# A change to a kernel

A Trainium2 kernel in raw Bass. Each change is traced through the code before it is run; then its result is given, and at the end why.

## The inputs

The reference program's inputs, by name, type and shape:

~~~text
x: float32 [4, 512, 128]
ctx_1024: float32 [4, 77, 128]
mask_BxS2_if1: int32 [4, 77]
mask_BxSxS2_ik1: int32 [4, 512, 77]
mask_Bx1xSxS2_ik1: int32 [4, 1, 512, 77]
L0_xattn_W: float32 [128, 128]
L0_xattn_diagonal: float32 [128]
L0_ffn_w_gate: float32 [128, 8]
L0_ffn_b_gate: float32 [8]
L0_ffn_W1: float32 [8, 128, 512]
L0_ffn_b1: float32 [8, 512]
L0_ffn_W2: float32 [8, 512, 128]
L0_ffn_b2: float32 [8, 128]
L1_xattn_wq: float32 [128, 128]
L1_xattn_bq: float32 [128]
L1_xattn_wk: float32 [128, 128]
L1_xattn_bk: float32 [128]
L1_xattn_wv: float32 [128, 128]
L1_xattn_bv: float32 [128]
L1_xattn_wo: float32 [128, 128]
L1_xattn_bo: float32 [128]
L1_ffn_w_gate: float32 [384, 128]
L1_ffn_w_up: float32 [384, 128]
L1_ffn_w_down: float32 [128, 384]
L2_xattn_w_q: float32 [128, 1024]
L2_xattn_w_k: float32 [128, 1024]
L2_xattn_w_v: float32 [128, 1024]
L2_xattn_w_0: float32 [1024, 128]
L2_xattn_gamma: float32 [128]
L2_xattn_beta: float32 [128]
L2_ffn_router_w: float32 [8, 128]
L2_ffn_w1: float32 [8, 128, 512]
L2_ffn_w2: float32 [8, 512, 128]
L3_xattn_W_out: float32 [128, 128]
L3_xattn_b_out: float32 [128]
L3_ffn_gate_w: float32 [8, 128]
L3_ffn_w1: float32 [8, 512, 128]
L3_ffn_w2: float32 [8, 128, 512]
L3_ffn_w3: float32 [8, 512, 128]
~~~

## The kernel

This version passes the check below. Parts that the changes do not touch are left out, as marked.

~~~python
from contextlib import ExitStack
import numpy as np
import concourse.bass as bass
from concourse import mybir
F32 = mybir.dt.float32
BF16 = mybir.dt.bfloat16
I32 = mybir.dt.int32
U32 = mybir.dt.uint32
ALU = mybir.AluOpType
ACT = mybir.ActivationFunctionType
AX = mybir.AxisListType
RED = bass.bass_isa.ReduceOp
P = 128
D = 128
B, S, J = 4, 512, 77
N = B * S
NT = N // P
TB = NT // B
BANK = 512
H = 16
HD = D // H
HJ = H * J
QH = H // 4
QJ = QH * J
E = 8
F = 512
FC = F // P
# ... lines 28 to 41 stand in the diff
    pass
def ge(eng, sem, value):
    if not (isinstance(value, int) and value <= 0):
        eng.wait_ge(sem, value)
class Chain:
    def __init__(self, sem):
        self.sem, self.n = sem, 0
    def __call__(self, ins):
        ins.then_inc(self.sem, 1)
        self.n = self.n + 1
        return self.n
    def wait(self, eng):
        ge(eng, self.sem, self.n)
class Fetch:
    def __init__(self, sem):
        self.sem, self.n = sem, 0
    def __call__(self, ins):
        ins.then_inc(self.sem, 16)
# ... lines 60 to 71 stand in the diff
                m.dve(dve.bn_stats(m.stats[:, i, :], m.x[:, i, :]))
            m.dve.wait(dve)
            for i in range(NT):
                m.dve(dve.bn_aggr(m.mv[:, i, :], m.stats[:, i, :]))
            m.dve.wait(dve)
# ... lines 77 to 79 left out
            m.dve.wait(dve)
            m.dve(dve.scalar_tensor_tensor(m.nmr[:, :], m.mv[:, :, 0], -1.0, m.rstd[:, :], ALU.mult, ALU.mult))
            m.dve.wait(dve)
# ... lines 83 to 85 left out
            for q in (1, 3):
                dve.wait_ge(m.ln_turned, 4 * k + q + 1)
                dve.tensor_copy(m.xnT[:, q * BANK:(q + 1) * BANK], m.ps[q][:, :]).then_inc(m.ln_copied, 1)
        @block.scalar
# ... lines 90 to 100 stand in the diff
                if i % 4 == 3:
                    ins.then_inc(m.ln_turned, 1)
def load(nc, m, a):
    with nc.Block() as block:
        @block.sync
        def _(sp):
            sp.dma_start(m.x[:, :, :], a["x"].rearrange("b (i p) d -> p (b i) d", p=P)).then_inc(m.loaded, 16)
            sp.dma_start(m.ident[:, :], a["ident"]).then_inc(m.loaded, 16)
            sp.dma_start(m.ctxT[:, :, :], a["ctxT"]).then_inc(m.loaded, 16)
            for r in range(3):
                sp.dma_start(m.ctxT3[:, :, r * J:(r + 1) * J], a["ctxT"]).then_inc(m.loaded, 16)
            for name, tile in m.given.items():
                sp.dma_start(tile[:, :], a[name]).then_inc(m.loaded, 16)
            sp.wait_ge(m.loaded, 16 * (6 + len(m.given)))
        @block.vector
        def _(dve):
            m.dve(dve.memset(m.ones1[:, :], 1.0))
            dve.wait_ge(m.loaded, 16 * (6 + len(m.given)))
            for name in m.narrow:
# ... lines 120 to 126 stand in the diff
    maski = sb("a0_maski", [1, B * J], I32)
    qT = sb("a0_qT", [P, N])
    pr = sb("a0_pr", [P, B, TB, J])
    prT = sb("a0_prT", [J, N])
    mx = sb("a0_mx", [P, B, TB])
    rden = sb("a0_rden", [P, NT])
    ctx_loaded, k_ready, k_done, bias_done, q_ready, q_done, s_ready, sub_done, exp_done, t_ready, t_done, o_ready, x_done = (
        sem("a0_" + n) for n in ("ctx_loaded", "k_ready", "k_done", "bias_done", "q_ready", "q_done", "s_ready", "sub_done",
                                 "exp_done", "t_ready", "t_done", "o_ready", "x_done"))
    with nc.Block() as block:
        @block.sync
        def _(sp):
            sp.dma_start(ctxv[:, :, 0:D], a["ctx"].rearrange("b j d -> j b d")).then_inc(ctx_loaded, 16)
            sp.dma_start(maski[:, :], a["mask0"].rearrange("b j -> (b j)").unsqueeze(0)).then_inc(ctx_loaded, 16)
        @block.tensor
        def _(pe):
            pe.matmul(m.ps[7][:, 0:B * J], m.w0T[:, :], m.ctxT[:, :, :], start=True, stop=True).then_inc(k_ready, 1)
            for s in range(B + 3):
                if s < B:
                    ge(pe, q_done, s - 1)
                    pe.matmul(m.ps[s % 2][:, :], m.w0T[:, :], m.xnT[:, s * S:(s + 1) * S],
                              start=True, stop=True).then_inc(q_ready, 1)
                if 1 <= s <= B:
                    b = s - 1
                    pe.wait_ge(q_done, b + 1)
                    if b == 0:
                        pe.wait_ge(k_done, 1)
# ... lines 154 to 159 left out
                    ins.then_inc(s_ready, 1)
                if 2 <= s <= B + 1:
                    b = s - 2
                    pe.wait_ge(exp_done, b + 1)
# ... lines 164 to 166 left out
                    ins.then_inc(t_ready, 1)
                if 3 <= s:
                    b = s - 3
                    pe.wait_ge(t_done, b + 1)
# ... lines 171 to 179 left out
        def _(dve):
# ... lines 181 to 187 left out
            for s in range(B + 3):
# ... lines 189 to 191 left out
                if 1 <= s <= B:
# ... lines 193 to 197 left out
                    dve.tensor_tensor(pr[:, b, :, :], sc, mx[:, b, :].unsqueeze(2).broadcast_to([P, TB, J]),
                                      ALU.subtract).then_inc(sub_done, 1)
                if 3 <= s:
# ... lines 201 to 205 left out
                    m.dve.wait(dve)
# ... lines 207 to 211 left out
                    m.dve.wait(dve)
                    dve.sem_inc(x_done, 1)
        @block.scalar
        def _(act):
            for s in range(1, B + 2):
                if s <= B:
                    b = s - 1
                    act.wait_ge(sub_done, b + 1)
                    act.activation(pr[:, b, :, :], pr[:, b, :, :], ACT.Exp).then_inc(exp_done, 1)
                if s >= 2:
                    b = s - 2
                    act.wait_ge(t_ready, b + 1)
                    act.copy(prT[:, b * S:(b + 1) * S], m.ps[(4, 7)[b % 2]][0:J, :]).then_inc(t_done, 1)
def moe(nc, m, a, sem, sb, name, blocks, topk, cap, biased, gated, act_fn, x_stage):
# ... lines 226 to 235 left out
    def loads(sp):
        for n, t in weights:
# ... lines 238 to 244 stand in the diff
        sem(f"{name}_{n}") for n in (
        "logits_ready", "shifted", "exped", "sel_ready", "rank_ready", "slots_known", "index_ready", "index_done",
        "table_ready", "xn_out", "xT_ready", "xT_done", "h_ready", "h_act", "h_done", "hT_ready", "hT_done",
        "y_ready", "y_done", "gnow_done", "snow_done", "pool_pass"))
    x_in, scattered = ([sem(f"{name}_{n}{sl}") for sl in range(U)] for n in ("x_in", "scattered"))
    back_in = [sem(f"{name}_back_in{q}") for q in range(B)]
    bt = lambda ap: ap.unsqueeze(1).broadcast_to([P, NT, E])
    be = lambda ap: ap.unsqueeze(2).broadcast_to([P, NT, E])
    wt = [sb(f"{name}_wt{i}", [P, NT]) for i in range(k)]
    btabi = sb(name + "_btabi", [1, G], I32)
    gidx = sb(name + "_gidx", [P, G], U32)
    sidx = sb(name + "_sidx", [P, G], U32)
    pairs_in, pairs_out = a["pairs_in"][0:Q * P, :], a[f"{name}_pairs_out"]
    with ExitStack() as inner:
        tp = lambda n, shape, dt=F32: inner.enter_context(nc.sbuf_tensor(f"{name}_{n}", shape, dt))
        lg, l2 = tp("lg", [P, NT, E]), tp("l2", [P, NT, E])
# ... lines 261 to 277 left out
        with nc.Block() as block:
            @block.sync
            def _(sp):
                for j in range(k):
                    sp.dma_start(pairs_in[j * N:(j + 1) * N, :].rearrange("(i p) d -> p i d", p=P), m.xn[:, :, :]).then_inc(xn_out, 16)
                sp.wait_ge(xn_out, 16 * k)
            @block.tensor
            def _(pe):
                for i in range(NT):
                    ins = pe.matmul(m.ps[0][:, i * E:(i + 1) * E], m.xnT[:, i * P:(i + 1) * P], m.small[name + "_router"][:, :],
                                    start=True, stop=True)
                ins.then_inc(logits_ready, 1)
                pe.wait_ge(sel_ready, 1)
                pe.matmul(m.ps[1][:, 0:P], m.tri[:, :], sel[:, :, :], start=True, stop=True)
                pe.matmul(m.ps[2][:, 0:P], m.onesb[:, :], sel[:, :, :], start=True, stop=True).then_inc(rank_ready, 1)
                for q in range(Q):
                    pe.wait_ge(slots_known, q // NT + 1)
                    ins = pe.matmul(m.ps[3][:, 0:2 * G], rowhot[:, q, :], code[:, q, :, :], start=(q == 0), stop=(q == Q - 1))
                ins.then_inc(index_ready, 1)
            @block.scalar
            def _(act):
                act.wait_ge(shifted, 1)
                sl = tuple([slice(None)] * len(dif.shape))
                act.activation(ex[sl], dif[sl], ACT.Exp).then_inc(exped, 1)
            @block.vector
            def _(dve):
# ... lines 304 to 365 left out
                for j in range(k):
                    own = slice(j * NT, (j + 1) * NT)
                    each = lambda t, n: t.unsqueeze(2).broadcast_to([P, NT, n])
                    row = lambda t, n: t.unsqueeze(1).broadcast_to([P, NT, n])
# ... lines 370 to 408 left out
    with nc.Block() as block:
# ... lines 410 to 503 left out
        def _(dve):
            def body(n, sl):
# ... lines 506 to 530 left out
                if (at := back(n, sl, 3)):
# ... lines 532 to 535 left out
                    dve.wait_ge(y_ready, g + 1)
                    ge(dve, scattered[ss], 16 * nn)
                    if biased:
                        dve.tensor_tensor(yb[:, ss, :], m.ps[7][:, 0:D],
                                          b2[:, bass.ds(e, 1), :].rearrange("p e d -> p (e d)"), ALU.add).then_inc(y_done, 1)
# ... lines 541 to 544 left out
    with nc.Block() as block:
        @block.sync
        def _(sp):
            for q in scattered:
                sp.wait_ge(q, 16 * IT)
            rows = pairs_out.rearrange("(q p) d -> p q d", p=P)
            for b in range(B):
                for j in range(k):
                    tiles = slice(j * NT + b * TB, j * NT + (b + 1) * TB)
                    sp.dma_start(got[:, tiles, :], rows[:, tiles, :]).then_inc(back_in[b], 16)
        @block.vector
        def _(dve):
            if x_stage:
                m.dve(dve.tensor_tensor(m.x[:, :, :], m.x[:, :, :], m.xn[:, :, :], ALU.add))
                m.dve.wait(dve)
            for b in range(B):
                dve.wait_ge(back_in[b], 16 * k)
                for j in range(k):
                    for i in range(b * TB, (b + 1) * TB):
# ... lines 564 to 614 stand in the diff
    with eng.Fori(1, B) as b:
# ... lines 616 to 619 left out
def due(b, t, by):
    while t < by:
        b, t = b - 1, t + TB
    if isinstance(b, int) and not 0 <= b < B:
# ... lines 624 to 641 stand in the diff
    prT = sb(name + "_prT", [P, 2, NC * P])
    mx = sb(name + "_mx", [P, 2, H])
    rden = sb(name + "_rden", [P, 2, H])
    o = sb(name + "_o", [P, 2, D])
    oT = sb(name + "_oT", [P, 2, P])
    if masked:
        maski = sb(name + "_maski", [P, NT, J], I32)
# ... lines 649 to 682 stand in the diff
                    ge(pe, sub_done, i)
                    for r in range(4):
                        ins = pe.matmul(scores[r], qT[:, t * P:(t + 1) * P],
                                        kb[:, bass.ds(at[0], 1), r * QH:(r + 1) * QH, :].rearrange("p b h j -> p (b h j)"),
                                        start=True, stop=not masked)
                    if masked:
                        for r in range(4):
# ... lines 690 to 695 stand in the diff
                    ge(pe, x_done, i)
                    pe.transpose(OB[:, 0:P], o[:, at[1] % 2, :], m.ident[:, :]).then_inc(oT_ready, 1)
                if (at := due(b, t, 2)):
                    i = at[0] * TB + at[1]
# ... lines 700 to 753 stand in the diff
                    dve.wait_ge(pv_ready, i + 1)
                    dve.reciprocal(rden[:, at[1] % 2, :], pv[:, :, HD]).then_inc(rden_done, 1)
                    dve.wait_ge(rden_done, i + 1)
                    dve.tensor_tensor(o[:, at[1] % 2, :].rearrange("p (h e) -> p h e", e=HD), pv[:, :, 0:HD],
                                      rden[:, at[1] % 2, :].unsqueeze(2).broadcast_to([P, H, HD]), ALU.mult).then_inc(o_done, 1)
                if (at := due(b, t, 3)):
                    i = at[0] * TB + at[1]
                    dve.wait_ge(y_ready, i + 1)
                    xi = m.x[:, bass.ds(i, 1), :].rearrange("p i d -> p (i d)")
                    dve.tensor_tensor(xi, xi, OB[:, P:P + D], ALU.add).then_inc(x_done, 1)
            rotate(dve, body, 3)
# ... lines 765 to 796 stand in the diff
    G = sb("a2_G", [P, B, H, J])
    vwf = sb("a2_vwf", [P, B, NC, D])
    y = sb("a2_y", [P, NT, D])
    (w_in, mask_in, k_ready, k_done, g_ready, g_done, mm_ready, mm_done, vw_ready, vw_done, vw_back, q_done,
     s_ready, mask_applied, max_done, sub_done, exp_done, sum_done, rden_done, norm_done, t_ready, t_done,
     pv_ready, y_done, pool_pass, var_done, std_done) = (
        sem("a2_" + n) for n in (
        "w_in", "mask_in", "k_ready", "k_done", "g_ready", "g_done", "mm_ready", "mm_done", "vw_ready", "vw_done",
        "vw_back", "q_done", "s_ready", "mask_applied", "max_done", "sub_done", "exp_done", "sum_done",
        "rden_done", "norm_done", "t_ready", "t_done", "pv_ready", "y_done", "pool_pass", "var_done",
        "std_done"))
    vw_out = [sem(f"a2_vw_out{n}") for n in range(4)]
    m01 = sb("a2_m01", [P, NT, J])
    with ExitStack() as inner:
        tmp = lambda n, shape: inner.enter_context(nc.sbuf_tensor("a2_" + n, shape, F32))
        k2T, M, vw = tmp("k2T", [P, PAIRS, B * J]), tmp("M", [P, H * D]), tmp("vw", [J, B, H * D // 2])
        VH = H * D // 2 // BANK
        with nc.Block() as block:
            @block.sync
            def _(sp):
                for t, src in ((wk, a["a2_wk"]), (wqT, a["a2_wqT"]), (wvT, a["a2_wvT"]), (w0, a["a2_w0"])):
# ... lines 818 to 820 left out
                sp.dma_start(maski[:, :, :], a["mask2"].rearrange("b (i p) j -> p (b i) j", p=P)).then_inc(mask_in, 16)
# ... lines 822 to 828 left out
                rows = a["vw"].rearrange("b h j d -> b (h j) d")
                for b in range(B):
                    full = HJ // P
                    sp.dma_start(vwf[:, b, 0:full, :], rows[b, 0:full * P, :].rearrange("(c p) d -> p c d", p=P)).then_inc(vw_back, 16)
                    sp.dma_start(vwf[0:HJ - full * P, b, full, :], rows[b, full * P:, :]).then_inc(vw_back, 16)
                sp.wait_ge(vw_back, 16 * 2 * B)
            def g_pair(pe, c):
                pe.wait_ge(k_done, c + 1)
                ge(pe, g_done, 2 * c)
                for r in range(2):
                    rows = slice(KH * r, KH * r + KH)
                    pe.matmul(m.ps[2 + r][:, 0:B * J], wqT[rows, c, :], k2T[rows, c, :], start=True, stop=True).then_inc(g_ready, 1)
            @block.tensor
            def _(pe):
                pe.wait_ge(w_in, 96)
                for c in range(PAIRS):
                    ge(pe, k_done, c - 1)
                    pe.matmul(m.ps[c % 2][:, 0:B * J], wk[:, c, :], m.ctxT[:, :, :], start=True, stop=True).then_inc(k_ready, 1)
# ... lines 847 to 849 left out
                for c in range(PAIRS):
                    ge(pe, mm_done, 2 * (c - 1))
                    for r in range(2):
                        rows = slice(KH * r, KH * r + KH)
# ... lines 854 to 876 left out
            def _(act):
                for h in range(H):
                    act.wait_ge(g_ready, h + 1)
                    act.copy(G[:, :, h, :], m.ps[2 + h % 2][:, 0:B * J].rearrange("p (b j) -> p b j", b=B)).then_inc(g_done, 1)
                for n in range(B * 2 * VH):
                    half, q = n // VH, n % VH
                    act.wait_ge(vw_ready, n + 1)
                    if q == 0:
                        ge(act, vw_out[half % 4], 16 * (half // 4))
                    act.copy(vw[:, half % 4, q * BANK:(q + 1) * BANK], m.ps[n % 2][0:J, :]).then_inc(vw_done, 1)
    qT = sb("a2_qT", [P, S])
    SLOTS = 4
    pr = sb("a2_pr", [P, SLOTS, HJ])
    prT = sb("a2_prT", [P, 2, NC * P])
    mx, sm, rden = (sb("a2_" + n, [P, SLOTS, H]) for n in ("mx", "sm", "rden"))
    scores = [m.ps[i][:, 0:QJ] for i in range(4)]
    PV = m.ps[6]
    hj = lambda ap: ap.rearrange("p (h j) -> p h j", h=H)
    wide = lambda ap: ap.unsqueeze(2).broadcast_to([P, H, J])
    with nc.Block() as block:
        @block.gpsimd
        def _(pool):
            def body(b, t):
                if t == 0 and not (isinstance(b, int) and b == B):
                    ge(pool, s_ready, TB * b)
                    pool.sem_inc(pool_pass, 1)
                    pool.tensor_copy(qT[:, :], m.xnT[:, bass.ds(b * S, S)]).then_inc(q_done, 1)
                if (at := due(b, t, 1)):
                    i = at[0] * TB + at[1]
                    pool.wait_ge(rden_done, i + 1)
                    p = hj(pr[:, at[1], :])
                    pool.tensor_tensor(p, p, wide(rden[:, at[1], :]), ALU.mult).then_inc(norm_done, 1)
            rotate(pool, body, 1)
# ... lines 910 to 971 left out
        def _(act):
            def body(b, t):
# ... lines 974 to 977 left out
                if (at := due(b, t, 2)):
                    i = at[0] * TB + at[1]
                    for g, group in enumerate(GROUPS):
# ... lines 981 to 983 left out
                        bank = m.ps[4 + (NG * at[1] + g) % 2]
                        at0 = P * group[0]
                        if len(group) * P + at0 > HJ:
                            c = CHUNKS[group[-1]]
                            full = len(group) - 1
                            act.copy(prT[:, at[1] % 2, at0:at0 + full * P], bank[:, 0:full * P])
                            act.copy(prT[0:c.width, at[1] % 2, at0 + full * P:at0 + full * P + P],
                                     bank[0:c.width, full * P:full * P + P]).then_inc(t_done, 1)
                        else:
                            act.copy(prT[:, at[1] % 2, at0:at0 + len(group) * P], bank[:, 0:len(group) * P]).then_inc(t_done, 1)
            rotate(act, body, 2)
    with nc.Block() as block:
        @block.vector
        def _(dve):
            for i in range(NT):
                m.dve(dve.bn_stats(m.stats[:, i, :], y[:, i, :]))
            m.dve.wait(dve)
            for i in range(NT):
                m.dve(dve.bn_aggr(m.mv[:, i, :], m.stats[:, i, :]))
            m.dve.wait(dve)
# ... lines 1004 to 1006 left out
            m.dve.wait(dve)
            m.dve(dve.reciprocal(m.rstd[:, :], m.std[:, :]))
            m.dve.wait(dve)
            m.dve(dve.scalar_tensor_tensor(m.nmr[:, :], m.mv[:, :, 0], -1.0, m.rstd[:, :], ALU.mult, ALU.mult))
            m.dve.wait(dve)
            for i in range(NT):
                m.dve(dve.tensor_scalar(y[:, i, :], y[:, i, :], m.rstd[:, i:i + 1], m.nmr[:, i:i + 1], ALU.mult, ALU.add))
            m.dve.wait(dve)
            rows = lambda v: v[:, :].unsqueeze(1).broadcast_to([P, NT, D])
            m.dve(dve.tensor_tensor(y[:, :, :], y[:, :, :], rows(gamma), ALU.mult))
            m.dve(dve.tensor_tensor(m.x[:, :, :], m.x[:, :, :], rows(beta), ALU.add))
            m.dve.wait(dve)
            m.dve(dve.tensor_tensor(m.x[:, :, :], m.x[:, :, :], y[:, :, :], ALU.add))
            m.dve.wait(dve)
        @block.scalar
        def _(act):
            act.wait_ge(var_done, 1)
            act.activation(m.std[:, :], m.var[:, :], ACT.Sqrt).then_inc(std_done, 1)
HID = 384
HC = HID // P
# ... lines 1027 to 1033 stand in the diff
    ws, winv = sb("f1_ws", [P, NBLK]), sb("f1_winv", [P, NBLK])
    up, gate, sig = (sb("f1_" + n, [P, HC, N]) for n in ("up", "gate", "sig"))
    (w_in, w_done, wT_ready, wT_done, most_ready, most_done, xq_done, mm_ready, mm_done, up_scaled, gate_done,
     sig_done, up_done, o_done, down_ready, x_done, scale_ready) = (
        sem("f1_" + n) for n in (
        "w_in", "w_done", "wT_ready", "wT_done", "most_ready", "most_done", "xq_done", "mm_ready", "mm_done",
        "up_scaled", "gate_done", "sig_done", "up_done", "o_done", "down_ready", "x_done", "scale_ready"))
    XQ, UP, GATE, G2, OUT = range(5)
    part = sb("f1_part", [P, 5, 12])
    most, over, sc, inv = (sb("f1_" + n, [P, 5]) for n in ("most", "over", "sc", "inv"))
    scug = sb("f1_scug", [P, 1])
    col = lambda t, q: t[:, q:q + 1]
    with nc.Block() as block:
        @block.sync
        def _(sp):
            sp.dma_start(w[:, 0:HC, :], a["f1_up"]).then_inc(w_in, 16)
            sp.dma_start(w[:, HC:2 * HC, :], a["f1_gate"]).then_inc(w_in, 16)
            sp.dma_start(w[:, 2 * HC:3 * HC, :], a["f1_down"]).then_inc(w_in, 16)
        @block.gpsimd
        def _(pool):
            for n, (q, count) in enumerate(((XQ, 1), (UP, 2), (G2, 1), (OUT, 1))):
                pool.wait_ge(most_ready, n + 1)
                pool.partition_all_reduce(over[:, q:q + count], most[:, q:q + count], P, RED.max).then_inc(most_done, 1)
                if n == 1:
                    pool.wait_ge(up_scaled, 1)
                    for c in range(HC):
                        pool.tensor_scalar(up[:, c, :], up[:, c, :], col(inv, UP), MAGIC, ALU.mult, ALU.add).then_inc(up_done, 1)
        @block.tensor
        def _(pe):
# ... lines 1063 to 1068 left out
            for n in range(8 * HC):
                q, mat = n // (2 * HC), n % (2 * HC)
                ge(pe, mm_done, n - 7)
                pe.matmul(m.ps[n % 8][:, :], wT[:, mat, :], m.xnT[:, q * BANK:(q + 1) * BANK], start=True, stop=True).then_inc(mm_ready, 1)
            pe.wait_ge(mm_done, 8 * HC)
            for i in range(NT):
                if i % 4 == 0:
                    pe.wait_ge(o_done, i // 4 + 1)
# ... lines 1077 to 1082 left out
        def _(act):
            for n in range(8 * HC):
                q, mat = n // (2 * HC), n % (2 * HC)
                act.wait_ge(mm_ready, n + 1)
                act.copy((up, gate)[mat // HC][:, mat % HC, q * BANK:(q + 1) * BANK], m.ps[n % 8][:, :]).then_inc(mm_done, 1)
            for c in range(HC):
                act.wait_ge(gate_done, c + 1)
                act.activation(sig[:, c, :], gate[:, c, :], ACT.Sigmoid).then_inc(sig_done, 1)
# ... lines 1091 to 1156 left out
def build(nc, a, upto=8):
    with ExitStack() as ctx:
        def sem(name):
            return ctx.enter_context(nc.semaphore(name))
        def sb(name, shape, dt=F32):
            return ctx.enter_context(nc.sbuf_tensor(name, shape, dt))
        m = Machine()
        m.all_banks = ctx.enter_context(nc.psum_tensor("banks", [P, 8, BANK], F32))
        m.ps = [m.all_banks[:, i, :] for i in range(8)]
        m.x, m.xn = sb("x", [P, NT, D]), sb("xn", [P, NT, D])
        m.xnT = sb("xnT", [P, N])
        m.ident = sb("ident", [P, P])
        m.ctxT = sb("ctxT", [P, B, J])
        m.ctxT3 = sb("ctxT3", [P, B, 3 * J])
        m.ones1 = sb("ones1", [1, P])
        m.stats, m.mv = sb("stats", [P, NT, 6]), sb("mv", [P, NT, 2])
        m.var, m.std, m.rstd, m.nmr = (sb(n, [P, NT]) for n in ("var", "std", "rstd", "nmr"))
        m.small = {n: sb("c_" + n, list(shape), dt) for n, (shape, dt) in SMALL.items()}
# ... lines 1175 to 1178 left out
        m.dve = Chain(sem("dve_chain"))
        m.ln_var, m.ln_std, m.ln_xn, m.ln_turned, m.ln_copied = (sem("ln_" + n) for n in ("var", "std", "xn", "turned", "copied"))
        m.loaded = sem("loaded")
        m.fetch = Fetch(sem("fetched"))
        zeroed, stored = sem("zeroed"), sem("stored")
# ... lines 1184 to 1188 left out
        with nc.Block() as block:
            @block.gpsimd
            def _(pool):
                pool.memset(zero[:, :], 0.0).then_inc(zeroed, 1)
            @block.sync
            def _(sp):
                sp.wait_ge(zeroed, 1)
# ... lines 1196 to 1201 stand in the diff
                own.append(nc.alloc_semaphore(name=name))
# ... lines 1203 to 1215 stand in the diff
                sp.dma_start(a["out"].rearrange("b (i p) d -> p (b i) d", p=P), m.x[:, :, :]).then_inc(stored, 16)
                sp.wait_ge(stored, 32)
GMAX = 40
SMALL = dict(
# ... lines 1220 to 1226 stand in the diff
    restart=((P, E * NT), F32), one8=((P, E), F32),
)
STAGES = [
    (attention0, {}),
    (moe, dict(name="m0", blocks=24, topk=1, cap=0, biased=True, gated=False, act_fn=None, x_stage=False)),
    (attention8, dict(name="a1", scale=HD ** -0.5, projected=True, masked=False)),
# ... lines 1233 to 1238 left out
def arrays(v):
    c = np.ascontiguousarray
    ctx = np.asarray(v["ctx_1024"])
    rows = lambda w, n: c(np.broadcast_to(w, (n,) + w.shape))
    chunked = lambda w: c(w.reshape(w.shape[0], FC, P, D).transpose(0, 2, 1, 3).reshape(w.shape[0], P, FC * D))
    pairs = lambda w: w.reshape(PAIRS, P, D).transpose(1, 0, 2)
    def vmask():
        k = np.zeros((P, NC, CH), np.float32)
        for n, ch in enumerate(CHUNKS):
# ... lines 1248 to 1250 left out
    def split3(value):
        parts, rest = [], np.float32(value)
        for _ in range(3):
            parts.append((np.array([rest]).view(np.uint32) & 0xffff0000).view(np.float32)[0])
            rest = np.float32(rest - parts[-1])
        return np.broadcast_to(np.array(parts, np.float32)[:, None], (3, QJ))
    o = dict(
        x=v["x"], ctx=ctx, ctxT=c(ctx.transpose(2, 0, 1)), mask0=v["mask_BxS2_if1"],
        w0T=c(v["L0_xattn_W"].T), diag0=c(v["L0_xattn_diagonal"].reshape(P, 1)),
        m0_router=v["L0_ffn_w_gate"], m0_rbias=rows(v["L0_ffn_b_gate"], P),
        m0_w1=v["L0_ffn_W1"], m0_w2=chunked(v["L0_ffn_W2"]),
        m0_b1=c(np.broadcast_to(v["L0_ffn_b1"][:, None, :], (E, P, F))),
# ... lines 1263 to 1270 stand in the diff
        f1_up=v["L1_ffn_w_up"].reshape(HC, P, D).transpose(1, 0, 2), f1_gate=v["L1_ffn_w_gate"].reshape(HC, P, D).transpose(1, 0, 2),
# ... lines 1272 to 1275 left out
        vmask=vmask(), qmask=(np.arange(P)[:, None] // HD == np.arange(H)).astype(np.float32),
        identb=np.eye(P, dtype=np.float32), ones3=np.ones((3, P), np.float32), neps=split3(-EPS2),
        ident=np.eye(P, dtype=np.float32), tri=np.triu(np.ones((P, P), np.float32), 1), onesb=np.ones((P, P), np.float32),
# ... lines 1279 to 1284 left out
def kernel(**inputs):
# ... lines 1286 to 1292 left out
    a["vw"] = nc.dram_tensor("value_rows", (B, H, J, D), F32, kind="Internal").ap()
# ... lines 1294 to 1299 left out
~~~

## The check

Each version is built for the chip and then run in the instruction-level simulator with its race detector on. The run must end, and the outputs must be finite and agree with the reference within bounds. A version can fail by a data race, a semaphore race, a deadlock, NaN or inf, wrong values, a read of memory that it has not written, or a refusal by the build. The simulator fills memory that was never written with NaN and refuses most reads of bytes that still belong to an earlier tile.

## Change 1, to the kernel above

~~~diff
--- before.py
+++ after.py
@@ -28,14 +28,13 @@
 LN_EPS = 1e-5
 MASKED = -1e20
 MAGIC = 1.5 * 2.0 ** 23
+CH = (P - 2) // J + 2
 class Chunk:
     def __init__(self, at):
         self.at, self.width = at, min(P, HJ - at)
-        self.row, self.h0 = at % J, at // J
-        self.heads = (at + self.width - 1) // J - self.h0 + 1
+        self.row, self.h0 = at % J, min(at // J, H - CH)
 CHUNKS = [Chunk(at) for at in range(0, HJ, P)]
 NC = len(CHUNKS)
-CH = max(c.heads for c in CHUNKS)
 GROUPS = [range(g, min(g + 4, NC)) for g in range(0, NC, 4)]
 NG = len(GROUPS)
 class Machine:
@@ -60,12 +59,18 @@
         self.n = self.n + 1
     def wait(self, eng):
         eng.wait_ge(self.sem, 16 * self.n)
-def layer_norm(nc, m, k, loads=None):
+def nothing(engine):
+    pass
+def layer_norm(nc, m, k, loads=nothing, pe_work=nothing, act_work=nothing, pool_work=nothing):
     with nc.Block() as block:
-        if loads is not None:
+        if loads is not nothing:
             @block.sync
             def _(sp):
                 loads(sp)
+        if pool_work is not nothing:
+            @block.gpsimd
+            def _(pool):
+                pool_work(pool)
         @block.vector
         def _(dve):
             for i in range(NT):
@@ -90,11 +95,13 @@
         def _(act):
             act.wait_ge(m.ln_var, k + 1)
             act.activation(m.std[:, :], m.var[:, :], ACT.Sqrt).then_inc(m.ln_std, 1)
+            act_work(act)
             for q in (0, 2):
                 act.wait_ge(m.ln_turned, 4 * k + q + 1)
                 act.copy(m.xnT[:, q * BANK:(q + 1) * BANK], m.ps[q][:, :]).then_inc(m.ln_copied, 1)
         @block.tensor
         def _(pe):
+            pe_work(pe)
             for i in range(NT):
                 pe.wait_ge(m.ln_xn, NT * k + i + 1)
                 ins = pe.transpose(m.ps[i // 4][:, i % 4 * P:i % 4 * P + P], m.xn[:, i, :], m.ident[:, :])
@@ -120,7 +127,7 @@
                 m.dve(dve.tensor_copy(m.small[name][:, :], m.given[name][:, :]))
             m.dve.wait(dve)
 def attention0(nc, m, a, sem, sb):
-    yield None
+    yield ()
     kT = sb("a0_kT", [P, B, J])
     ctxv = sb("a0_ctxv", [J, B, D + 1])
     madd = sb("a0_madd", [1, B * J])
@@ -238,7 +245,7 @@
             dst = t[:, :, :, :].rearrange("p e c d -> p e (c d)") if n == "w2" else t[:, :, :]
             for half in (slice(0, E // 2), slice(E // 2, E)):
                 m.fetch(sp.dma_start(dst[:, half, :], a[f"{name}_{n}"][half, :, :].rearrange("e p f -> p e f")))
-    yield loads
+    yield (loads,)
     fetched = m.fetch.n
     (logits_ready, shifted, exped, sel_ready, rank_ready, slots_known, index_ready, index_done, table_ready, xn_out,
      xT_ready, xT_done, h_ready, h_act, h_done, hT_ready, hT_done, y_ready, y_done, gnow_done, snow_done, pool_pass) = (
@@ -564,51 +571,49 @@
                         m.dve(dve.scalar_tensor_tensor(m.x[:, i, :], got[:, j * NT + i, :], wt[j][:, i:i + 1], m.x[:, i, :],
                                                        ALU.mult, ALU.add))
                     m.dve.wait(dve)
-def context_heads(nc, m, a, sem, sb, name, keys, values, projected, kbias, vbias):
-    kT = sb(name + "_kT", [P, B, J]) if projected else m.ctxT
+def context_heads(m, sem, sb, name, keys, kbias, values, vbias):
+    kT = sb(name + "_kT", [P, B, J]) if keys is not None else m.ctxT
     kb = sb(name + "_kb", [P, B, H, J])
     vf = sb(name + "_vf", [P, B, NC, CH * (HD + 1)])
-    k_ready, k_biased, kb_done, v_ready, zeroed = (
-        sem(f"{name}_{n}") for n in ("k_ready", "k_biased", "kb_done", "v_ready", "zeroed"))
-    with nc.Block() as block:
-        @block.vector
-        def _(dve):
-            for b in range(B):
-                dve.memset(m.ps[b][:, 0:NC * CH * HD], 0.0).then_inc(zeroed, 1)
-            if projected:
-                dve.wait_ge(k_ready, 1)
-                dve.tensor_scalar(kT[:, :, :], m.ps[7][:, 0:B * J].rearrange("p (b j) -> p b j", b=B),
-                                  kbias[:, 0:1], None, ALU.add).then_inc(k_biased, 1)
-            for b in range(B):
-                out = vf[:, b, :, :].rearrange("p c (h e) -> p (c h) e", e=HD + 1)
-                mask = m.small["vmask"][:, :]
-                dve.wait_ge(v_ready, b + 1)
-                m.dve(dve.tensor_tensor(out[:, :, 0:HD], m.ps[b][:, 0:NC * CH * HD].rearrange("p (c e) -> p c e", e=HD),
-                                        mask.unsqueeze(2).broadcast_to([P, NC * CH, HD]), ALU.mult))
-                m.dve(dve.tensor_copy(out[:, :, HD], mask))
-            m.dve.wait(dve)
-        @block.gpsimd
-        def _(pool):
-            if projected:
-                pool.wait_ge(k_biased, 1)
-            for b in range(B):
-                pool.tensor_tensor(kb[:, b, :, :], kT[:, b, :].unsqueeze(1).broadcast_to([P, H, J]),
-                                   m.small["qmask"][:, :].unsqueeze(2).broadcast_to([P, H, J]), ALU.mult).then_inc(kb_done, 1)
-            pool.wait_ge(kb_done, B)
-        @block.tensor
-        def _(pe):
-            if projected:
-                pe.matmul(m.ps[7][:, 0:B * J], keys[:, :], m.ctxT[:, :, :], start=True, stop=True).then_inc(k_ready, 1)
-            for b in range(B):
-                pe.wait_ge(zeroed, b + 1)
-                for n, c in enumerate(CHUNKS):
-                    o = m.ps[b][0:c.width, n * CH * HD:n * CH * HD + c.heads * HD]
-                    cols = slice(c.h0 * HD, (c.h0 + c.heads) * HD)
-                    ins = pe.matmul(o, m.ctxT3[:, b, c.row:c.row + c.width], values[:, cols], start=True, stop=not projected)
-                    if projected:
-                        ins = pe.matmul(o, m.ones1[0:1, 0:c.width], vbias[0:1, cols], start=False, stop=True)
-                ins.then_inc(v_ready, 1)
-    return kb, vf
+    vraw = sb(name + "_vraw", [P, B, NC * CH * HD])
+    k_ready, k_done, kb_done, v_ready, v_copied, v_biased, vf_done = (
+        sem(f"{name}_{n}") for n in ("k_ready", "k_done", "kb_done", "v_ready", "v_copied", "v_biased", "vf_done"))
+    def pe_work(pe):
+        if keys is not None:
+            pe.matmul(m.ps[6][:, 0:B * J], keys[:, :], m.ctxT[:, :, :], start=True, stop=True).then_inc(k_ready, 1)
+        for b in range(B):
+            ge(pe, v_copied, b - 1)
+            for n, c in enumerate(CHUNKS):
+                ins = pe.matmul(m.ps[4 + b % 2][:, n * CH * HD:(n + 1) * CH * HD], m.ctxT3[:, b, c.row:c.row + P],
+                                values[:, c.h0 * HD:(c.h0 + CH) * HD], start=True, stop=True)
+            ins.then_inc(v_ready, 1)
+    def act_work(act):
+        if keys is not None:
+            act.wait_ge(k_ready, 1)
+            act.copy(kT[:, :, :], m.ps[6][:, 0:B * J].rearrange("p (b j) -> p b j", b=B)).then_inc(k_done, 1)
+        for b in range(B):
+            act.wait_ge(v_ready, b + 1)
+            act.copy(vraw[:, b, :], m.ps[4 + b % 2][:, 0:NC * CH * HD]).then_inc(v_copied, 1)
+    def pool_work(pool):
+        if keys is not None:
+            pool.wait_ge(k_done, 1)
+            pool.tensor_scalar(kT[:, :, :], kT[:, :, :], kbias[:, 0:1], None, ALU.add).then_inc(k_done, 1)
+            pool.wait_ge(k_done, 2)
+        mask = m.small["vmask"][:, :]
+        for b in range(B):
+            pool.tensor_tensor(kb[:, b, :, :], kT[:, b, :].unsqueeze(1).broadcast_to([P, H, J]),
+                               m.small["qmask"][:, :].unsqueeze(2).broadcast_to([P, H, J]), ALU.mult).then_inc(kb_done, 1)
+            out = vf[:, b, :, :].rearrange("p c (h e) -> p (c h) e", e=HD + 1)
+            pool.wait_ge(v_copied, b + 1)
+            if vbias is not None:
+                pool.tensor_tensor(vraw[:, b, :], vraw[:, b, :], vbias[:, :], ALU.add).then_inc(v_biased, 1)
+                pool.wait_ge(v_biased, b + 1)
+            pool.tensor_tensor(out[:, :, 0:HD], vraw[:, b, :].rearrange("p (c e) -> p c e", e=HD),
+                               mask.unsqueeze(2).broadcast_to([P, NC * CH, HD]), ALU.mult).then_inc(vf_done, 1)
+            pool.tensor_copy(out[:, :, HD], mask).then_inc(vf_done, 1)
+        pool.wait_ge(kb_done, B)
+        pool.wait_ge(vf_done, 2 * B)
+    return kb, vf, pe_work, act_work, pool_work
 def rotate(eng, body, lag):
     for t in range(TB):
         body(0, t)
@@ -624,18 +629,18 @@
         return None
     return b, t - by
 def attention8(nc, m, a, sem, sb, name, scale, projected, masked):
-    yield None
     if projected:
-        keys, values, wo, bo = m.small["wkT"], m.small["wvT"], m.small["woT"], m.small["bo"]
-        kb, vf = context_heads(nc, m, a, sem, sb, name, keys, values, True, m.small["bk"], m.small["bv"])
+        kb, vf, *work = context_heads(m, sem, sb, name, m.small["wkT"], m.small["bk"], m.small["wvT"], m.small["bv"])
+        wo, bo = m.small["woT"], m.small["bo"]
     else:
+        kb, vf, *work = context_heads(m, sem, sb, name, None, None, m.ident, None)
         wo, bo = m.small["woutT"], m.small["bout"]
-        kb, vf = context_heads(nc, m, a, sem, sb, name, None, m.ident, False, None, None)
-    (q_ready, q_done, s_ready, sub_done, exp_done, t_ready, t_done, pv_ready, o_done, oT_ready,
-     oT_done, y_ready, x_done, max_done, rden_done, mask_in, pool_pass, mask_done) = (
+    yield nothing, *work
+    (q_ready, q_biased, q_done, s_ready, sub_done, exp_done, t_ready, t_done, pv_ready, o_done, oT_ready,
+     oT_done, y_ready, x_biased, x_done, max_done, rden_done, mask_in, pool_pass, mask_done) = (
         sem(f"{name}_{n}") for n in (
-        "q_ready", "q_done", "s_ready", "sub_done", "exp_done", "t_ready", "t_done", "pv_ready",
-        "o_done", "oT_ready", "oT_done", "y_ready", "x_done", "max_done", "rden_done", "mask_in",
+        "q_ready", "q_biased", "q_done", "s_ready", "sub_done", "exp_done", "t_ready", "t_done", "pv_ready",
+        "o_done", "oT_ready", "oT_done", "y_ready", "x_biased", "x_done", "max_done", "rden_done", "mask_in",
         "pool_pass", "mask_done"))
     qT = sb(name + "_qT", [P, S])
     pr = sb(name + "_pr", [P, 2, HJ])
@@ -649,34 +654,31 @@
         madd = sb(name + "_madd", [P, NT, J], BF16)
     scores = [m.ps[i][:, 0:QJ] for i in range(4)]
     PV, OB = m.ps[6], m.ps[7]
-    def tbank(g):
-        return m.ps[4 + g % 2]
+    LATE = NG - 1
     with nc.Block() as block:
         if masked:
             @block.sync
             def _(sp):
                 sp.dma_start(maski[:, :, :], a["mask3"].rearrange("b (i p) j -> p (b i) j", p=P)).then_inc(mask_in, 16)
-        if not projected:
-            @block.gpsimd
-            def _(pool):
-                def prepare(b):
-                    ge(pool, s_ready, TB * b)
-                    pool.sem_inc(pool_pass, 1)
-                    pool.tensor_copy(qT[:, :], m.xnT[:, bass.ds(b * S, S)]).then_inc(q_done, 1)
+        @block.gpsimd
+        def _(pool):
+            def prepare(b):
+                ge(pool, s_ready, TB * b)
+                pool.sem_inc(pool_pass, 1)
+                pool.tensor_copy(qT[:, :], m.xnT[:, bass.ds(b * S, S)]).then_inc(q_done, 1)
+            if not projected:
                 prepare(0)
-                with pool.Fori(1, B) as b:
-                    prepare(b)
+            pool.tensor_tensor(m.x[:, :, :], m.x[:, :, :], bo[:, :].unsqueeze(1).broadcast_to([P, NT, D]), ALU.add).then_inc(x_biased, 1)
+            if projected:
+                pool.wait_ge(q_biased, B - 1)
+            with pool.Fori(1, B) as b:
+                prepare(b)
         @block.tensor
         def _(pe):
-            def project_q(b):
-                ge(pe, x_done, TB * b - 3)
-                pe.matmul(OB[:, :], m.small["wqT"][:, :], m.xnT[:, bass.ds(b * S, S)], start=True, stop=True).then_inc(q_ready, 1)
             def body(b, t):
                 if (at := due(b, t, 0)):
                     i = at[0] * TB + at[1]
                     if t == 0:
-                        if projected:
-                            project_q(b)
                         pe.wait_ge(q_done, at[0] + 1)
                         if masked:
                             ge(pe, mask_done, 1)
@@ -690,6 +692,19 @@
                             ins = pe.matmul(scores[r], m.small["identb"][:, :],
                                             madd[:, bass.ds(i, 1), :].broadcast_to([P, QH, J]), start=False, stop=True)
                     ins.then_inc(s_ready, 1)
+                def turn(groups):
+                    if (at := due(b, t, 1)):
+                        i = at[0] * TB + at[1]
+                        if 0 in groups:
+                            pe.wait_ge(exp_done, i + 1)
+                        for g in groups:
+                            ge(pe, t_done, NG * i + g - 1)
+                            for n, ch in enumerate(GROUPS[g]):
+                                c = CHUNKS[ch]
+                                ins = pe.transpose(m.ps[4 + (NG * at[1] + g) % 2][0:c.width, n * P:(n + 1) * P],
+                                                   pr[:, at[1] % 2, c.at:c.at + c.width], m.ident[:, :])
+                            ins.then_inc(t_ready, 1)
+                turn(range(LATE))
                 if (at := due(b, t, 3)):
                     i = at[0] * TB + at[1]
                     pe.wait_ge(o_done, i + 1)
@@ -700,54 +715,48 @@
                     pe.wait_ge(t_done, NG * (i + 1))
                     ge(pe, o_done, i)
                     for n, c in enumerate(CHUNKS):
-                        ins = pe.matmul(PV[:, c.h0 * 9:(c.h0 + c.heads) * 9], prT[0:c.width, at[1] % 2, n * P:(n + 1) * P],
-                                        vf[0:c.width, bass.ds(at[0], 1), n, 0:c.heads * 9].rearrange("p b e -> p (b e)"),
+                        ins = pe.matmul(PV[:, c.h0 * 9:(c.h0 + CH) * 9], prT[0:c.width, at[1] % 2, n * P:(n + 1) * P],
+                                        vf[0:c.width, bass.ds(at[0], 1), n, :].rearrange("p b e -> p (b e)"),
                                         start=(n == 0), stop=(n == NC - 1), skip_group_check=True)
                     ins.then_inc(pv_ready, 1)
+                turn([LATE])
                 if (at := due(b, t, 3)):
                     i = at[0] * TB + at[1]
                     pe.wait_ge(oT_done, i + 1)
-                    pe.matmul(OB[:, P:P + D], oT[:, at[1] % 2, :], wo[:, :], start=True, stop=False)
-                    pe.matmul(OB[:, P:P + D], m.ones1[0:1, :], bo[0:1, :], start=False, stop=True).then_inc(y_ready, 1)
-                if (at := due(b, t, 1)):
-                    i = at[0] * TB + at[1]
-                    pe.wait_ge(exp_done, i + 1)
-                    for g, group in enumerate(GROUPS):
-                        ge(pe, t_done, NG * i + g - 1)
-                        for n, ch in enumerate(group):
-                            c = CHUNKS[ch]
-                            ins = pe.transpose(m.ps[4 + (NG * at[1] + g) % 2][0:c.width, n * P:(n + 1) * P],
-                                               pr[:, at[1] % 2, c.at:c.at + c.width], m.ident[:, :])
-                        ins.then_inc(t_ready, 1)
+                    pe.matmul(OB[:, P:P + D], oT[:, at[1] % 2, :], wo[:, :], start=True, stop=True).then_inc(y_ready, 1)
+            if projected:
+                for b in range(B):
+                    pe.matmul(m.ps[b][:, :], m.small["wqT"][:, :], m.xnT[:, b * S:(b + 1) * S], start=True, stop=True).then_inc(q_ready, 1)
+                pe.wait_ge(q_biased, B - 1)
             rotate(pe, body, 3)
         @block.vector
         def _(dve):
+            if projected:
+                for b in range(B):
+                    dve.wait_ge(q_ready, b + 1)
+                    q = qT[:, :] if b == 0 else m.xnT[:, b * S:(b + 1) * S]
+                    dve.tensor_scalar(q, m.ps[b][:, :], m.small["bq"][:, 0:1], None, ALU.add).then_inc(q_biased if b else q_done, 1)
             if masked:
                 dve.wait_ge(mask_in, 16)
                 m.dve(dve.tensor_scalar(madd[:, :, :], maski[:, :, :], 0.0, MASKED, ALU.is_equal, ALU.mult))
                 m.dve.wait(dve)
                 dve.sem_inc(mask_done, 1)
+            dve.wait_ge(x_biased, 1)
             bank4 = m.all_banks[:, 0:4, 0:QJ].rearrange("p r (h j) -> p r h j", h=QH)
             def body(b, t):
                 if (at := due(b, t, 0)):
                     i = at[0] * TB + at[1]
-                    if projected and t == 0:
-                        dve.wait_ge(q_ready, b + 1)
-                        ge(dve, s_ready, TB * b)
-                        dve.tensor_scalar(qT[:, :], OB[:, :], m.small["bq"][:, 0:1], None, ALU.add).then_inc(q_done, 1)
                     dve.wait_ge(s_ready, i + 1)
                     dve.tensor_reduce(mx[:, t % 2, :], bank4, AX.X, ALU.max).then_inc(max_done, 1)
-                if (at := due(b, t, 3)):
-                    i = at[0] * TB + at[1]
-                    dve.wait_ge(oT_ready, i + 1)
-                    dve.tensor_copy(oT[:, at[1] % 2, :], OB[:, 0:P]).then_inc(oT_done, 1)
-                if (at := due(b, t, 0)):
-                    i = at[0] * TB + at[1]
                     dve.wait_ge(max_done, i + 1)
                     ge(dve, t_ready, NG * (i - 1))
                     dve.tensor_tensor(pr[:, t % 2, :].rearrange("p (r h j) -> p r h j", r=4, h=QH), bank4,
                                       mx[:, t % 2, :].rearrange("p (r h) -> p r h", r=4).unsqueeze(3).broadcast_to([P, 4, QH, J]),
                                       ALU.subtract).then_inc(sub_done, 1)
+                if (at := due(b, t, 3)):
+                    i = at[0] * TB + at[1]
+                    dve.wait_ge(oT_ready, i + 1)
+                    dve.tensor_copy(oT[:, at[1] % 2, :], OB[:, 0:P]).then_inc(oT_done, 1)
                 if (at := due(b, t, 2)):
                     i = at[0] * TB + at[1]
                     pv = PV[:, 0:H * 9].rearrange("p (h e) -> p h e", e=9)
@@ -765,32 +774,34 @@
         @block.scalar
         def _(act):
             def body(b, t):
+                def copy(groups):
+                    if (at := due(b, t, 1)):
+                        i = at[0] * TB + at[1]
+                        for g in groups:
+                            group = GROUPS[g]
+                            act.wait_ge(t_ready, NG * i + g + 1)
+                            if g == 0:
+                                ge(act, pv_ready, i - 1)
+                            bank, at0 = m.ps[4 + (NG * at[1] + g) % 2], P * group[0]
+                            full = sum(CHUNKS[ch].width == P for ch in group)
+                            ins = act.copy(prT[:, at[1] % 2, at0:at0 + full * P], bank[:, 0:full * P])
+                            if full < len(group):
+                                width = CHUNKS[group[-1]].width
+                                ins = act.copy(prT[0:width, at[1] % 2, at0 + full * P:at0 + full * P + P],
+                                               bank[0:width, full * P:full * P + P])
+                            ins.then_inc(t_done, 1)
+                copy(range(LATE))
                 if (at := due(b, t, 0)):
                     i = at[0] * TB + at[1]
                     act.wait_ge(sub_done, i + 1)
                     act.activation(pr[:, t % 2, :], pr[:, t % 2, :], ACT.Exp, scale=scale).then_inc(exp_done, 1)
-                if (at := due(b, t, 1)):
-                    i = at[0] * TB + at[1]
-                    for g, group in enumerate(GROUPS):
-                        act.wait_ge(t_ready, NG * i + g + 1)
-                        if g == 0:
-                            ge(act, pv_ready, i - 1)
-                        bank = m.ps[4 + (NG * at[1] + g) % 2]
-                        at0 = P * group[0]
-                        if len(group) * P + at0 > HJ:
-                            c = CHUNKS[group[-1]]
-                            full = len(group) - 1
-                            act.copy(prT[:, at[1] % 2, at0:at0 + full * P], bank[:, 0:full * P])
-                            act.copy(prT[0:c.width, at[1] % 2, at0 + full * P:at0 + full * P + P],
-                                     bank[0:c.width, full * P:full * P + P]).then_inc(t_done, 1)
-                        else:
-                            act.copy(prT[:, at[1] % 2, at0:at0 + len(group) * P], bank[:, 0:len(group) * P]).then_inc(t_done, 1)
+                copy([LATE])
             rotate(act, body, 1)
 EPS2 = 1e-6
 KH = 64
 PAIRS = H // 2
 def attention64(nc, m, a, sem, sb):
-    yield None
+    yield ()
     wk, wqT, wvT, w0 = (sb("a2_" + n, [P, PAIRS, P]) for n in ("wk", "wqT", "wvT", "w0"))
     gamma, beta = sb("a2_gamma", [P, D]), sb("a2_beta", [P, D])
     maski = sb("a2_maski", [P, NT, J], I32)
@@ -1027,7 +1038,7 @@
 QMAX = 2.0 ** 15 - 1
 TINY = 1e-12
 def ffn1(nc, m, a, sem, sb):
-    yield None
+    yield ()
     w = sb("f1_w", [P, 3 * HC, P])
     wT = sb("f1_wT", [P, 3 * HC, P])
     NBLK = 3 * HC * 4
@@ -1196,6 +1207,7 @@
                 sp.dma_start(a["m2_pairs_out"].rearrange("(q p) d -> p q d", p=P),
                              zero[:, :].unsqueeze(1).broadcast_to([P, 2 * NT, D])).then_inc(stored, 16)
                 sp.wait_ge(stored, 16)
+        used = []
         def stage(number, f, **kw):
             own = []
             def own_sem(name):
@@ -1203,13 +1215,14 @@
                 return own[-1]
             with ExitStack() as inner:
                 steps = f(nc, m, a, own_sem, lambda name, shape, dt=F32: inner.enter_context(nc.sbuf_tensor(name, shape, dt)), **kw)
-                loads = next(steps)
-                layer_norm(nc, m, number, loads)
+                layer_norm(nc, m, number, *next(steps))
+                if used:
+                    nc.clear_and_free_semaphores(used)
                 for _ in steps:
                     pass
-            nc.clear_and_free_semaphores(own)
+            return own
         for number, (f, kw) in enumerate(STAGES[:upto]):
-            stage(number, f, **kw)
+            used = stage(number, f, **kw)
         with nc.Block() as block:
             @block.sync
             def _(sp):
@@ -1220,7 +1233,7 @@
     w0T=((P, P), F32), diag0=((P, 1), F32), m0_router=((P, E), F32), m0_rbias=((P, E), F32),
     m2_router=((P, E), F32), m3_router=((P, E), F32),
     wqT=((P, P), F32), wkT=((P, P), F32), wvT=((P, P), F32), woT=((P, P), F32), bq=((P, 1), F32), bk=((P, 1), F32),
-    bv=((1, P), F32), bo=((1, P), F32), woutT=((P, P), F32), bout=((1, P), F32),
+    bv=((P, NC * CH * HD), F32), bo=((P, P), F32), woutT=((P, P), F32), bout=((P, P), F32),
     vmask=((P, NC * CH), F32), qmask=((P, H), F32), identb=((P, P), BF16), ones3=((3, P), BF16), neps=((3, QJ), BF16),
     tri=((P, P), BF16), onesb=((P, P), BF16), iota8=((P, E), F32), iota128=((P, NT), F32), iotag=((P, GMAX), F32), iotar=((P, P), F32),
     tile1=((P, 2 * NT), F32), part=((P, 1), F32),
@@ -1263,8 +1276,8 @@
         m0_b2=c(np.broadcast_to(v["L0_ffn_b2"][:, None, :], (E, P, D))),
         m2_router=c(v["L2_ffn_router_w"].T), m3_router=c(v["L3_ffn_gate_w"].T),
         wqT=c(v["L1_xattn_wq"].T), wkT=c(v["L1_xattn_wk"].T), wvT=c(v["L1_xattn_wv"].T), woT=c(v["L1_xattn_wo"].T),
-        bq=v["L1_xattn_bq"][:, None], bk=v["L1_xattn_bk"][:, None], bv=v["L1_xattn_bv"][None], bo=v["L1_xattn_bo"][None],
-        woutT=c(v["L3_xattn_W_out"].T), bout=v["L3_xattn_b_out"][None], mask3=v["mask_Bx1xSxS2_ik1"][:, 0],
+        bq=v["L1_xattn_bq"][:, None], bk=v["L1_xattn_bk"][:, None], bv=rows(np.concatenate([v["L1_xattn_bv"][c.h0 * HD:(c.h0 + CH) * HD] for c in CHUNKS]), P), bo=rows(v["L1_xattn_bo"], P),
+        woutT=c(v["L3_xattn_W_out"].T), bout=rows(v["L3_xattn_b_out"], P), mask3=v["mask_Bx1xSxS2_ik1"][:, 0],
         mask2=v["mask_BxSxS2_ik1"], a2_wk=v["L2_xattn_w_k"].reshape(D, PAIRS, P),
         a2_wqT=pairs(v["L2_xattn_w_q"].T), a2_wvT=pairs(v["L2_xattn_w_v"].T), a2_w0=pairs(v["L2_xattn_w_0"]),
         a2_gamma=rows(v["L2_xattn_gamma"], P), a2_beta=rows(v["L2_xattn_beta"], P),
~~~

### Trace

1. Hunks in order.
- Constants: `CH = (P - 2) // J + 2`, `h0` clamped to `H - CH`, `heads` removed.
- `layer_norm`: hooks for sync, Pool, ACT and PE.
- `yield` values become tuples.
- `context_heads`: its own block becomes hooks; new `vraw`, `v_copied`, `v_biased`, `vf_done`; banks 4, 5, 6.
- `attention8`: the query projection moves to banks 0-3, with biased queries stored in `xnT`; Pool adds the output bias into `m.x`; the transposes split by `LATE`; DVE and ACT are reordered.
- `stage`: semaphores of a stage are cleared after the next stage's `layer_norm`.
- `SMALL` and `arrays`: `bv`, `bo`, `bout` become full-partition rows.

2. Chunk numbers. HJ = 1232, so NC = 10 and the last width is 80. `CH` = 126 // 77 + 2 = 3. Chunk 0 has h0 0; chunk 1 (at 128) h0 1, row 51; chunk 8 (at 1024) h0 13; chunk 9 (at 1152) would be 14 and is clamped to 13. Does the clamp lose heads? Chunk 9 holds heads 14 and 15, inside 13..15. The largest row end is 76 + 128 = 204, below 3J = 231. Value columns end at 16 * 8 = 128. The bodies of `vmask` are left out; they must index by `h0`, and that cannot be confirmed here.

3. The V matmuls. Each writes `m.ps[4 + b % 2][:, n * CH * HD:(n + 1) * CH * HD]`, 24 columns, 240 in all, every one with `start=True`. Does a start destroy its neighbours? The Trainium skill's PSUM page says that such a matmul clears bits, not data, over the bank; no group here accumulates, so the earlier columns survive. For b = 2, `ge(pe, v_copied, 1)` covers the copy of b = 0; for b = 3 the wait is 2. Keys sit in bank 6, and `layer_norm` transposes use banks 0-3, so no bank is shared.

4. Can the hooks lock `layer_norm`? PE runs `pe_work` before its transposes; it needs ACT's `v_copied`. ACT runs `act_work` after Sqrt, which needs `ln_var` from DVE, which does not depend on PE at that point. ACT then needs `k_ready` and `v_ready`, which PE gives first. Pool waits only for ACT and itself. No cycle.

5. Pool work. Operands `kT`, `vraw`, `kb`, `vf`, `vmask`, `qmask`, `bk`, `bv` are all SBUF, so Pool may access them. ACT raises `k_done` to 1, Pool's in-place add raises it to 2, and `pool.wait_ge(k_done, 2)` guards the reads of `kT`. Can the wait for 1 be met by the wrong party? Pool's own increment lies after that wait. `v_biased` is waited at b + 1 before `vraw` is read again. Columns 0..7 and column 8 of each group in `vf` are disjoint. Without projection `kT` is `m.ctxT`, and it is only read. The final waits are `kb_done` B and `vf_done` 2 * B. `vraw` is fully written by four copies of 240 columns.

6. PV accumulation. `PV[:, c.h0 * 9:(c.h0 + CH) * 9]` ends at 144. Only n = 0 starts; later chunks overwrite clear columns and add to set ones. Surplus columns get masked zeros. Rows 80..127 of chunk 9 are excluded by `vf[0:c.width, ...]`.

7. Query projection. PE matmul b reads `xnT` slice b into bank b; DVE waits `q_ready` b + 1, then overwrites `qT` for b = 0 or the same slice for b = 1..3. Is a slice overwritten while still read? Matmul b is its only reader and has signalled. PE waits `q_biased` 3 and then `q_done` 1 before scores reuse banks 0-3, which covers all four DVE reads. Pool waits `q_biased` 3 before copying slices, and `s_ready` 4, 8, 12 before overwriting `qT`. Pool's first `q_done` needs `s_ready` 4, which needs DVE's `q_done` 1, so increments from the two engines are ordered.

8. Bias in `m.x`. Pool's add signals `x_biased`; DVE waits `x_biased` 1 before any `xi`. `bo` and `bout` are [P, P], broadcast over NT. `bv` concatenates ten pieces of 24 to 240, matching its shape and the `(n, h, e)` layout of `vraw`.

9. Transposes, step s. NG = 3, LATE = 2. Group index n = 3i + g waits `t_done` n - 1: tile 0 waits -1, 0, 1; tile 7 waits 20, 21, 22; tile 15 waits 44, 45, 46. That frees the bank used two groups earlier, and 12 groups per b keep the parity. ACT copies groups 0 and 1, then runs Exp of tile s, then group 2. Is there a cycle around `copy([LATE])`? Exp s needs DVE's sub s, which needs `t_ready` 3(s - 1), all given by PE at step s - 1. PE's late group needs only group 0 copied. PE step s + 1 group 1 needs all of tile s - 1 copied, given by ACT at the end of step s. PV of tile s - 2 waits 3(s - 1), given one step before. No cycle.

10. Slots. `prT` waits `pv_ready` i - 1 at g = 0. `pr` is freed by `t_ready`. `o` of tile s - 2 replaces s - 4, whose transpose DVE met through `oT_ready` a step earlier. Bank 7 alternates by `x_done` and `oT_done`, bank 6 by `o_done`. For group 2, `full` = 1 and width 80: both copies are in range, and the increment sits on the later one of the ACT queue, which the Trainium skill's PSUM page calls strict FIFO.

11. Semaphore clearing. `nc.clear_and_free_semaphores(used)` follows the `layer_norm` block, and the rest of the generator then allocates names straight away. Could a reused semaphore be incremented before the clear? Hook semaphores are allocated before the free, so they are distinct from `used`. Those allocated after the yield may take freed numbers, and their first block follows with no `layer_norm` between, as there was before. Whether the clear or block entry holds the engines is not printed, and the Trainium skill does not say. It remains the open risk. Two stages of up to about 40 names stay below the 256 on the core, of which some are reserved.

12. Space: `vraw` adds 3840 bytes to a stage with modest tiles, and `bv`, an entry of `SMALL`, adds 448 for the whole kernel; growth is small.

13. Forecast: no fault follows from the printed lines. The riskiest new access is DVE's overwrite of `xnT`, closed by `dve.wait_ge(q_ready, b + 1)` and `pool.wait_ge(q_biased, B - 1)`. The remaining doubt is a semaphore race at the moved clear. A pass is expected.

Verdict before the run: it passes the check (chance of passing: 70 in 100).

### Result

The version failed with a semaphore race.

~~~text
SemaphoreRace: SP (I-602) increments semaphore 119:m0_xn_out from 0 to 16 but is not ordered after Pool (I-598), which cleared it: on hardware the increment may land before that and be discarded.
~~~

## Trying a fix

Step 11 left this as its open risk: `nc.clear_and_free_semaphores(used)` follows `layer_norm`. Pool I-598 clears 119, SP I-602 adds 16 to it as reallocated `m0_xn_out`, with no block between. Clearing after `next(steps)`, before `layer_norm`, restores the intervening block and keeps hook semaphores distinct.

~~~diff
--- before.py
+++ after.py
@@ -1216,7 +1216,8 @@
             with ExitStack() as inner:
                 steps = f(nc, m, a, own_sem, lambda name, shape, dt=F32: inner.enter_context(nc.sbuf_tensor(name, shape, dt)), **kw)
-                layer_norm(nc, m, number, *next(steps))
+                hooks = next(steps)
                 if used:
                     nc.clear_and_free_semaphores(used)
+                layer_norm(nc, m, number, *hooks)
                 for _ in steps:
                     pass
~~~

The clear again precedes a whole `layer_norm` block, as in the passing version, and reused numbers are first incremented after it. Hooks hold numbers allocated before the free, so running them beside the clear touches none of `used`. No tile or semaphore is added. The remaining risk is a second fault in the rewritten `attention8` stages, which the run had not reached; the trace found none there, so a pass is likely. Chance of passing: 79 in 100.

The patched version passed the check.

The run confirms that the order through `layer_norm` holds and that the check finds no second fault behind it; nothing ran on a chip. The patch cures the fault: the clear really comes earlier, and only its place after `layer_norm` is given up. Hooks and late numbering stay. "No block between" rests partly on left-out lines 261 to 277. What in the `layer_norm` block orders SP after Pool is not printed either; that it does is inferred from the pass. A handshake from the clearing engine before the next block's increments would be another mend.

## Why change 1 failed

Deciding rule, from the message: an increment must be ordered after the clear of its semaphore, or it may be discarded. Before the change each stage cleared at its end, and the names allocated late in the next stage were first incremented only after that stage's `layer_norm` block.

On a chip, engines run independently and synchronise only through semaphores (the Trainium skill's architecture page), so a late clear could erase the 16 and `sp.wait_ge(xn_out, 16 * k)` could hang. Not run.

The trace in hindsight. Step 11 found the place but did not decide it. It said: "their first block follows with no `layer_norm` between, as there was before", and left the ordering as an "open risk" because what holds the engines "is not printed". That allowed for something that might hold SP behind the clear.

The first printed block of `moe` after the clear has an `@block.sync` body that starts with an unguarded `dma_start`. No printed line orders SP after the clearing engine, and this very diff took away the block that used to stand between. That was enough to count a race as likely. Step 13 instead ranked the `xnT` overwrite as riskiest and forecast a pass over an unclosed step.

To carry over. When a change moves the clearing and freeing of semaphores, list which names are allocated after it, and find for the first increment of each a wait or an intervening block that orders it after the clear; if no printed line does, count it as the likely failure.
